# A change to a kernel

A Trainium2 kernel in raw Bass. Each change is traced through the code before it is run; then its result is given, and at the end why.

## The inputs

From the reference program:

~~~python
kernel_name = 'mk_gnn_resnorm_d4_gnn_r8_3999c7'
~~~

The reference program's inputs, by name, type and shape:

~~~text
x: float32 [6250, 96]
src: int32 [106250]
dst: int32 [106250]
edge_attr_17: float32 [106250, 17]
edge_attr_32: float32 [106250, 32]
L0_gnn_W1: float32 [96, 17]
L0_gnn_b1: float32 [96]
L0_gnn_W2: float32 [96, 96]
L0_gnn_b2: float32 [96]
L0_gnn_Ws: float32 [96, 96]
L0_gnn_bs: float32 [96]
L0_gnn_Wn: float32 [96, 96]
L0_gnn_bn: float32 [96]
L1_gnn_W1: float32 [96, 96]
L1_gnn_b1: float32 [96]
L1_gnn_W2: float32 [96, 96]
L1_gnn_b2: float32 [96]
L1_gnn_gn1_w: float32 [96]
L1_gnn_gn1_b: float32 [96]
L1_gnn_gn1_a: float32 [96]
L1_gnn_gn2_w: float32 [96]
L1_gnn_gn2_b: float32 [96]
L1_gnn_gn2_a: float32 [96]
L2_gnn_W1_msg: float32 [96, 96]
L2_gnn_W1_edge: float32 [32, 96]
L2_gnn_W1_root: float32 [96, 96]
L2_gnn_b1: float32 [96]
L2_gnn_W2_msg: float32 [96, 96]
L2_gnn_W2_edge: float32 [32, 96]
L2_gnn_W2_root: float32 [96, 96]
L2_gnn_b2: float32 [96]
L3_gnn_W_lin: float32 [96, 96]
L3_gnn_b_lin: float32 [96]
L3_gnn_W_root: float32 [96, 96]
L3_gnn_b_root: float32 [96]
~~~

## The kernel

This version passes the check below. Parts that the changes do not touch are left out, as marked.

~~~python
import concourse.bass as bass
from concourse import mybir
from contextlib import ExitStack
P = 128
D = 96
N = 6250
E = 106250
ED0, ED2 = 17, 32
EPS = 1e-5
TILE = 128
TPC = 4
CHUNK = TILE * TPC
SLOTS = 8
BUFS = 4
ROUNDS = SLOTS // BUFS
CPH = 2
HALVES = SLOTS // CPH
HALF = CHUNK * CPH
STEP = CHUNK * SLOTS
ITERS = -(-E // STEP)
EP = ITERS * STEP
GT = 5
GROUP = GT * P
PAIRS = -(-N // (2 * GROUP))
GROUPS = 2 * PAIRS
NP = GROUPS * GROUP
NT = GROUPS * GT
BLK = 256
# ... lines 29 to 34 stand in the diff
STACK2 = PARTS * ED2
FLAT0 = ED0 * STEP // P
FLAT2 = ED2 * STEP // P
AHEAD = 2
FILTER, SUM, MAX = "filter", "sum", "max"
PASSES = [FILTER, SUM, SUM, MAX, MAX, SUM]
(M_W2_0, M_WS_0, M_WN_0, M_W1_1, M_W2_1, M_MSG1, M_ROOT1, M_MSG2, M_ROOT2, M_LIN, M_ROOT3) = range(11)
MATS = 11
(C_B1_0, C_B2_0, C_B_1, C_B_2, C_W_1, C_W_2, C_G_1, C_G_2, C_A_1, C_A_2) = range(10)
NCOL = 10
BF16_MAX = 3.3895313892515355e38
def at_least(engine, semaphore, value):
    if isinstance(value, int) and value <= 0:
        return
    engine.wait_ge(semaphore, value)
def settle(engine, tally):
    engine.sem_inc(tally, 1)
def before(i, k, lag):
    return i - (lag > k), (k - lag) % SLOTS
def within(g):
    return not isinstance(g, int) or 0 <= g < GROUPS
def over_groups(engine, step):
    for g in range(2):
        step(g, 0, g)
    with engine.Fori(1, PAIRS - 1) as j:
        for h in range(2):
            step(2 * j + h, j, h)
    for g in range(GROUPS - 2, GROUPS + 2):
        step(g, g // 2, g % 2)
def earlier(j, h, lag):
    return (j - 1 if lag > h else j) if lag < 2 else j - 1, (h - lag) % 2
def build(nc, x, mats, cols, edge_w, part_of, eye, node_ids, src_idx, dst_shifted, blk_first, ea17, ea32, out):
    f32, bf16, i32 = mybir.dt.float32, mybir.dt.bfloat16, mybir.dt.int32
    ALU, ACT, AX = mybir.AluOpType, mybir.ActivationFunctionType, mybir.AxisListType
    with ExitStack() as ctx:
        def sb(name, shape, dt=f32):
            return ctx.enter_context(nc.sbuf_tensor(name, shape, dt))
        def sem(name):
            return ctx.enter_context(nc.semaphore(name))
# ... lines 74 to 82 left out
        x1 = dram("x1", (NP, D))
        h1 = dram("h1", (NP, D))
        x2 = dram("x2", (NP, D))
        t3 = dram("t3", (NP, D))
        c1 = dram("c1", (NP, D))
        t4 = dram("t4", (NP, D))
        x3 = dram("x3", (NP, D))
        t5 = dram("t5", (NP, D))
# ... lines 91 to 97 left out
        w_stack = sb("w_stack", [STACK0, D], bf16)
        eye_sb = sb("eye_sb", [P, P])
        ids_sb = sb("ids_sb", [P, SEARCHES + 1])
        eps_sb = sb("eps_sb", [P, 1])
        def mat(m):
# ... lines 103 to 119 stand in the diff
        cap_sb = sb("cap_sb", [P, COLS], bf16)
# ... lines 121 to 139 left out
        mask_dinv = sb("mask_dinv", [P, NT])
        idx = [sb(f"idx{h}", [P, CPH * TPC], i32) for h in range(HALVES)]
        flags = [sb(f"flags{h}", [D, HALF], bf16) for h in range(HALVES)]
        edge_in = [sb(f"edge_in{h}", [STACK0, HALF], bf16) for h in range(HALVES)]
# ... lines 144 to 146 left out
        hid = [sb(f"hid{b}", [D + 1, CHUNK]) for b in range(2)]
        msg = [sb(f"msg{b}", [P, TPC * D]) for b in range(2)]
# ... lines 149 to 158 stand in the diff
        u = sb("u", [P, GT, D])
        y = [sb(f"y{h}", [P, GT, D]) for h in range(2)]
# ... lines 161 to 168 stand in the diff
        gn_mv = sb("gn_mv", [D, 2])
# ... lines 170 to 172 left out
            return gn[:, c:c + 1]
# ... lines 174 to 186 stand in the diff
        s_dst_in = sem("s_dst_in")
# ... lines 188 to 208 left out
        s_w_part = sem("s_w_part")
# ... lines 210 to 215 stand in the diff
        s_gath = [sem(f"s_gath{k}") for k in range(SLOTS)]
        s_hid = sem("s_hid")
        s_relu = sem("s_relu")
        s_w = sem("s_w")
        s_msg = sem("s_msg")
        s_xt = sem("s_xt")
        s_scan = sem("s_scan")
# ... lines 223 to 252 stand in the diff
                    "conv": by_conv, "conv_ev": by_conv, "conv_bn": by_conv, "gn": GN_STEPS * (conv is not None),
                    "relu": GROUPS * finish,
                }
                self.start = {name: counts.get(name, 0) for name in adds}
                for name, n in adds.items():
# ... lines 258 to 280 stand in the diff
        @block.sync
        def _(sp):
            def edge_pass(q, kind):
# ... lines 284 to 313 left out
                def load_flags(i, h):
                    e0 = ((i - q * ITERS) * HALVES + h) * HALF
                    sp.dma_start(flags[h][:], flag_row[:, bass.ds(e0, HALF)].to_broadcast([D, HALF])).then_inc(s_flags[h], 16)
# ... lines 317 to 322 left out
                def load_idx_behind(i, h):
                    i, h = (i, h + 1) if h + 1 < HALVES else (i + 1, 0)
                    for k in range(h * CPH, (h + 1) * CPH):
# ... lines 326 to 348 stand in the diff
                    for b in range(AHEAD):
# ... lines 350 to 358 left out
                    sp.wait_ge(s_parts_out0, 16 * AHEAD)
# ... lines 360 to 364 left out
                    sp.dma_start(dst_f.rearrange("(p c) a -> p (c a)", p=P), dst_cur_f[:]).then_inc(s_flag_out, 16)
                    sp.wait_ge(s_flag_made, 3)
                    sp.dma_start(cap_row.rearrange("a (p c) -> (a p) c", p=P), cap_sb[:]).then_inc(s_flag_out, 16)
# ... lines 368 to 381 stand in the diff
                        settle(sp, s_tally_sp)
# ... lines 383 to 390 left out
                if q == 1:
                    store_parts2(ITERS - 1)
                    sp.wait_ge(s_parts_out2, 16 * ITERS)
            def counts_shifted():
# ... lines 395 to 399 left out
                sp.dma_start(cnt_prev[:].rearrange("p (g t) -> p g t", t=GT),
# ... lines 401 to 416 stand in the diff
                edge_pass(q, kind)
# ... lines 418 to 423 left out
        def _(pool):
# ... lines 425 to 450 left out
            def fetch(q, ph):
# ... lines 452 to 456 left out
                for g in range(GROUPS):
                    if g >= 2:
                        pool.wait_ge(step[taken], ph.after(taken, g - 1))
                    for t in range(GT):
                        pool.indirect_dma_start(agg[g % 2][:, t, :], None, scan_rows,
                                                bass.IndirectOffsetOnAxis(ap=end_i[:, g * GT + t:g * GT + t + 1], axis=0)
                                                ).then_inc(pair["fetched"][g % 2], 16)
            for q, kind in enumerate(PASSES):
                edge_pass(q, kind)
                fetch(q, PHASES[q][0])
                last = PHASES[q][-1]
                table = "tab_out" if last.table is not None else "new_out"
                for h in range(2):
                    pool.wait_ge(pair[table][h], 16 * last.after(table, PAIRS))
        @block.tensor
# ... lines 472 to 482 stand in the diff
                    pe.wait_ge(s_relu, n + 1)
                    at_least(pe, s_msg, n - 1)
                    for j in range(TPC):
                        m = nc.tensor.matmul(ps_w[b][:, j * D:(j + 1) * D], hid[b][:, j::TPC], mat(M_W2_0), start=True, stop=True)
                    m.then_inc(s_w, 1)
# ... lines 488 to 509 left out
                def backward(i, k):
                    n, b = i * SLOTS + k, k % 2
                    pe.wait_ge(s_scan, n + 1)
                    at_least(pe, s_evac, n - 1)
# ... lines 514 to 531 stand in the diff
                with pe.Fori(first + 1, last + 1) as i:
# ... lines 533 to 538 stand in the diff
            def transpose_tiles(dst, src, semaphore):
                for b, (a, e) in enumerate(TCUT):
                    for t in range(a, e):
                        m = nc.tensor.transpose(dst[b][0:D, (t - a) * P:(t - a + 1) * P], src[:, t, :], eye_sb[:])
                m.then_inc(semaphore, 1)
            def conv_phase(ph):
                def one(g, j, h):
                    if within(g):
                        pe.wait_ge(step["masked"], ph.after("masked", g + 1))
                        at_least(pe, step["agg_ev"], ph.after("agg_ev", g))
                        transpose_tiles(ps_t, aggm[h], step["agg_tr"])
                    if within(g - 1):
                        _, b = earlier(j, h, 1)
                        pe.wait_ge(step["agg_ev"], ph.after("agg_ev", g))
                        at_least(pe, step["conv_ev"], ph.after("conv_ev", g - 1))
                        for c in range(2):
                            m = nc.tensor.matmul(ps_c[c][0:D, 0:GROUP // 2], mat(ph.conv[0])[0:D, :],
# ... lines 556 to 577 stand in the diff
                    if ph.tmat is not None and within(g - 2):
                        pe.wait_ge(step[ph.made], ph.after(ph.made, g - 1))
                        at_least(pe, step["new_ev"], ph.after("new_ev", g - 2))
                        transpose_tiles(ps_t2, new[h], step["new_tr"])
                    if ph.wn is not None and within(g):
                        pe.wait_ge(step["masked"], ph.after("masked", g + 1))
                        at_least(pe, step["agg_ev"], ph.after("agg_ev", g))
                        transpose_tiles(ps_t, aggm[h], step["agg_tr"])
                    if (ph.finish or ph.wn is not None) and within(g - 1):
                        at_least(pe, step[ph.opening], ph.after(ph.opening, g - 2))
# ... lines 588 to 594 stand in the diff
                                m = nc.tensor.matmul(ps_z[b][:, t * D:(t + 1) * D], agg_t[b][:, t * P:(t + 1) * P], mat(ph.wn),
# ... lines 596 to 604 left out
                if ph.finish or ph.wn is not None or ph.tmat is not None:
                    over_groups(pe, one)
            pe.wait_ge(s_const, 96)
# ... lines 608 to 615 stand in the diff
                        conv_phase(ph)
# ... lines 617 to 619 left out
        def _(act):
            def edge_pass(q, kind):
                def hidden(i, k):
# ... lines 623 to 629 stand in the diff
                    at_least(act, s_rows_out[m], 16 * (i * ROUNDS + k // BUFS))
                    nc.scalar.activation(back[m][:], ps_back[b][:, 0:TPC * D], ACT.Copy).then_inc(s_evac, 1)
                    act.wait_ge(s_evac, n + 1)
# ... lines 633 to 645 stand in the diff
                    for k in range(SLOTS):
                        chunk(i, k, SLOTS)
                for k in range(SLOTS - lag, SLOTS):
                    backward(last, k)
            def evacuate(dst, banks, semaphore):
                for b, (a, e) in enumerate(TCUT):
                    m = nc.scalar.activation(dst[0:D, a * P:e * P], banks[b][0:D, 0:(e - a) * P], ACT.Copy)
                m.then_inc(semaphore, 1)
            def conv_phase(ph):
                def one(g, j, h):
                    if within(g):
# ... lines 657 to 661 left out
                        m.then_inc(step["agg_ev"], 1)
                    if within(g - 1):
                        act.wait_ge(step["conv"], ph.after("conv", g))
# ... lines 665 to 668 left out
                over_groups(act, one)
# ... lines 670 to 692 stand in the diff
                        at_least(act, step["z"], ph.after("z", g - 1))
                        evacuate(agg_t[h], ps_t, step["agg_ev"])
                    if ph.tmat is not None and within(g - 2):
                        act.wait_ge(step["new_tr"], ph.after("new_tr", g - 1))
# ... lines 697 to 713 stand in the diff
                        at_least(act, pair["tab_out"][h], 16 * ph.after("tab_out", j - 1))
                        if ph.tscale:
                            for t in range(GT):
                                m = nc.scalar.activation(tab[h][:, t, :], ps_tab[:, t * D:(t + 1) * D], ACT.Copy,
                                                         scale=dinv[:, bass.ds((g - 2) * GT + t, 1)])
# ... lines 719 to 721 left out
                over_groups(act, one)
# ... lines 723 to 730 stand in the diff
# ... lines 731 to 737 left out
        def _(dve):
            def make_flags():
                dve.wait_ge(s_dst_in, 48)
                nc.vector.tensor_tensor(keep_sb[:], dst_cur[:], dst_prev[:], ALU.is_equal).then_inc(s_flag_made, 1)
                nc.vector.tensor_copy(dst_cur_f[:], dst_cur[:]).then_inc(s_flag_made, 1)
                dve.wait_ge(s_flag_made, 2)
                nc.vector.tensor_scalar(cap_half[:], keep_sb[:], -0.5, BF16_MAX, ALU.add, ALU.mult).then_inc(s_flag_half, 1)
                dve.wait_ge(s_flag_half, 1)
# ... lines 746 to 753 stand in the diff
# ... lines 754 to 819 left out
            def edge_pass(q, kind):
                op0, op1 = (ALU.min, ALU.max) if kind == MAX else (ALU.mult, ALU.add)
                def filtered(i, k):
                    n, b = i * SLOTS + k, k % 2
                    dve.wait_ge(s_w, n + 1)
                    dve.wait_ge(s_gath[k], 16 * TPC * (i + 1))
                    at_least(dve, s_xt, n - 1)
                    nc.vector.tensor_tensor(msg[b][:], ps_w[b][:, 0:TPC * D], rows[k][:], ALU.mult).then_inc(s_msg, 1)
                def reduce(i, k):
                    n, h, b = i * SLOTS + k, k // CPH, k % 2
                    lo = (k % CPH) * CHUNK
                    dve.wait_ge(s_xt, n + 1)
                    dve.wait_ge(s_flags[h], 16 * (i + 1))
                    at_least(dve, s_back, n + 1 - BUFS)
                    at_least(dve, s_scan, n)
                    nc.vector.tensor_tensor_scan(out=scan[k % BUFS][:], data0=flags[h][:, lo:lo + CHUNK], data1=ps_x[b][0:D, :],
                                                 initial=scan[(k - 1) % BUFS][:, CHUNK - 1:CHUNK], op0=op0, op1=op1
# ... lines 837 to 845 stand in the diff
                def iteration(i, behind, more):
# ... lines 847 to 862 left out
                    if q == 0:
                        split_layer0(i + AHEAD, 0)
                iteration(first, 0, True)
# ... lines 866 to 871 stand in the diff
                at_least(dve, step["agg_tr"], ph.after("agg_tr", g - 1))
                nc.vector.tensor_tensor(aggm[h][:], agg[h][:],
                                        mask[:, bass.ds(g * GT, GT)].unsqueeze(2).to_broadcast([P, GT, D]),
                                        ALU.mult).then_inc(step["masked"], 1)
            def conv_phase(ph):
                def one(g, j, h):
                    if within(g):
                        masked(ph, g, j, h)
                    if within(g - 2):
                        dve.wait_ge(step["conv_ev"], ph.after("conv_ev", g - 1))
                        for c in range(2):
                            n0 = (g - 2) * GROUP + c * (GROUP // 2)
                            width = min(GROUP // 2, N - n0) if isinstance(g, int) else GROUP // 2
                            m = nc.vector.bn_stats(conv_stats[:, bass.ds(2 * (g - 2) + c, 1), :].rearrange("d a s -> d (a s)"),
                                                   conv[:, bass.ds(n0, width)])
                        m.then_inc(step["conv_bn"], 1)
# ... lines 888 to 904 left out
            def node_phase(ph):
                def chain(g, j, h):
# ... lines 907 to 910 left out
                    if ph.has_pre:
# ... lines 912 to 914 left out
                        else:
                            scale = mask if ph.scale is None else ph.scale
                            dve.wait_ge(pair["fetched"][h], 16 * GT * ph.after("fetched", j + 1))
# ... lines 918 to 922 left out
                        m.then_inc(step["pre"], 1)
                        dve.wait_ge(step["pre"], ph.after("pre", g + 1))
                        now = z[:]
# ... lines 926 to 956 stand in the diff
                    settle(dve, s_tally_dve)
                    for t in range(GT):
# ... lines 959 to 969 stand in the diff
                    if within(g - 1):
                        chain(g - 1, *earlier(j, h, 1))
# ... lines 972 to 974 left out
# ... lines 975 to 990 stand in the diff
# ... lines 991 to 1042 left out
~~~

## The check

Each version is built for the chip and then run in the instruction-level simulator with its race detector on. The run must end, and the outputs must be finite and agree with the reference within bounds. A version can fail by a data race, a semaphore race, a deadlock, NaN or inf, wrong values, a read of memory that it has not written, or a refusal by the build. The simulator fills memory that was never written with NaN and refuses most reads of bytes that still belong to an earlier tile. The race detector takes semaphore waits and drains, with what follows from them, as order. Queue order serves between TensorE's matmuls and transposes, except in the row-tile case below; on another engine it does not order a compute instruction's write after an earlier compute instruction's read, whatever the distance. It also counts as data races, when nothing orders them, two engines on one PSUM bank and 32-partition quadrant, reads included; two matmuls from different row tiles of one tiling mode into one bank and quadrant; and two Pool instructions in which different Q7 cores both read or both write the same 16 partitions, the cores being counted from each operand's start partition. A wait on an engine's compute instruction covers its earlier compute instructions. Most reads of SBUF or PSUM bytes last written under another tensor's name are refused, padding included.

## Change 1, to the kernel above

~~~diff
--- before.py
+++ after.py
@@ -29,6 +29,9 @@
 NBLK = EP // BLK
 SEARCHES = ROUNDS * ITERS
 assert SEARCHES >= NT
+ROOT_SLOTS = 2
+NT_ROOM = ROOT_SLOTS * ITERS
+assert NT_ROOM >= NT and SLOTS == 4 * ROOT_SLOTS
 COLS = EP // P
 PARTS = 3
 STACK0 = 6 * ED0
@@ -103,17 +106,21 @@
             return mats_sb[:, m * D:(m + 1) * D]
         def col(c):
             return cols_sb[:, c:c + 1]
-        node_room = sb("node_room", [P, NP])
-        conv = node_room[0:D, :]
-        root_all = node_room[:, 0:NT * D].rearrange("p (n d) -> p n d", d=D)
-        early_room = sb("early_room", [P, NT * D])
-        sum_all = early_room[:].rearrange("p (n d) -> p n d", d=D)
+        rows_a = sb("rows_a", [P, NT_ROOM, D])
+        room_b = sb("room_b", [P, NT_ROOM * D])
+        rows_b = room_b[:].rearrange("p (n d) -> p n d", d=D)
         lo = [COLS, 2 * COLS] + [2 * COLS + (b + 1) * FLAT0 for b in range(AHEAD + 1)]
-        dst_cur_f, cap_half = early_room[:, 0:lo[0]], early_room[:, lo[0]:lo[1]]
-        raw0 = [early_room[:, lo[1 + b]:lo[2 + b]] for b in range(AHEAD)]
-        rest0 = early_room[:, lo[1 + AHEAD]:lo[2 + AHEAD]]
-        raw2, rest2 = early_room[:, 0:FLAT2], early_room[:, FLAT2:2 * FLAT2]
-        assert max(lo[2 + AHEAD], 2 * FLAT2) <= NT * D
+        dst_cur_f, cap_half = room_b[:, 0:lo[0]], room_b[:, lo[0]:lo[1]]
+        raw0 = [room_b[:, lo[1 + b]:lo[2 + b]] for b in range(AHEAD)]
+        rest0 = room_b[:, lo[1 + AHEAD]:lo[2 + AHEAD]]
+        assert lo[2 + AHEAD] <= NT * D
+        room_c = sb("room_c", [P, NP])
+        root_all = room_c[:, 0:NT_ROOM * D].rearrange("p (n d) -> p n d", d=D)
+        conv = room_c[0:D, :]
+        raw2, rest2 = room_c[:, 0:FLAT2], room_c[:, FLAT2:2 * FLAT2]
+        assert NT_ROOM * D <= NP
+        root_in = sb("root_in", [P, D])
+        root_t = sb("root_t", [D + 1, P])
         dst_cur = sb("dst_cur", [P, COLS], i32)
         dst_prev = sb("dst_prev", [P, COLS], i32)
         keep_sb = sb("keep_sb", [P, COLS], bf16)
@@ -149,10 +156,8 @@
         scan = [sb(f"scan{k}", [D, CHUNK]) for k in range(BUFS)]
         back = [sb(f"back{k}", [P, TPC * D]) for k in range(BUFS)]
         agg = [sb(f"agg{h}", [P, GT, D]) for h in range(2)]
-        own = [sb(f"own{h}", [P, GT, D]) for h in range(2)]
-        res_all = sb("res_all", [P, NT, D])
         aggm = [sb(f"aggm{h}", [P, GT, D]) for h in range(2)]
-        own_t = [sb(f"own_t{h}", [D + 1, GROUP]) for h in range(2)]
+        relu_t = [sb(f"relu_t{h}", [D, GROUP]) for h in range(2)]
         agg_t = [sb(f"agg_t{h}", [D + 1, GROUP]) for h in range(2)]
         new_t = sb("new_t", [D + 1, GROUP])
         z = sb("z", [P, GT, D])
@@ -161,8 +166,8 @@
         stats = sb("stats", [P, GT, 6])
         mv = [sb(f"mv{h}", [P, GT, 2]) for h in range(2)]
         std = sb("std", [P, GT])
-        rstd = sb("rstd", [P, GT])
-        shift = sb("shift", [P, GT])
+        rstd_all = sb("rstd_all", [P, NT_ROOM])
+        shift_all = sb("shift_all", [P, NT_ROOM])
         new = [sb(f"new{h}", [P, GT, D]) for h in range(2)]
         tab = [sb(f"tab{h}", [P, GT, D]) for h in range(2)]
         conv_stats = sb("conv_stats", [D, 2 * GROUPS, 6])
@@ -174,13 +179,15 @@
         bank = [ctx.enter_context(nc.psum_tensor(f"bank{b}", [P, 512], f32)) for b in range(8)]
         ps_x = [bank[0], bank[1]]
         ps_back = [bank[2], bank[3]]
-        ps_hid = [bank[4], bank[5]]
+        ps_hid = bank[4]
         ps_w = [bank[6], bank[7]]
         ps_t = [bank[0], bank[1]]
         ps_t2 = [bank[2], bank[3]]
         ps_z = [bank[4], bank[5]]
         ps_tab = bank[6]
         ps_c = [bank[6], bank[7]]
+        ps_root_t = bank[5][0:D, 0:P]
+        ps_root = bank[5][:, P:P + D]
         TCUT = [(0, 4), (4, GT)]
         s_const = sem("s_const")
         s_ones = sem("s_ones")
@@ -210,6 +217,11 @@
         s_w_stack = sem("s_w_stack")
         s_res = sem("s_res")
         s_sum = sem("s_sum")
+        s_root_in = sem("s_root_in")
+        s_root_tr = sem("s_root_tr")
+        s_root_ev = sem("s_root_ev")
+        s_root = sem("s_root")
+        s_root_out = sem("s_root_out")
         s_idx = [sem(f"s_idx{h}") for h in range(HALVES)]
         s_flags = [sem(f"s_flags{h}") for h in range(HALVES)]
         s_edge = [sem(f"s_edge{h}") for h in range(HALVES)]
@@ -223,30 +235,30 @@
         s_back = sem("s_back")
         s_evac = sem("s_evac")
         s_rows_out = [sem(f"s_rows_out{k}") for k in range(BUFS)]
-        s_tally_sp, s_tally_pool, s_tally_dve = (sem(f"s_tally_{e}") for e in ("sp", "pool", "dve"))
+        s_tally_sp, s_tally_pool, s_tally_act, s_tally_dve = (sem(f"s_tally_{e}") for e in ("sp", "pool", "act", "dve"))
         GN_STEPS = 9
-        pair = {name: [sem(f"n_{name}{h}") for h in range(2)] for name in ("fetched", "own", "new_out", "tab_out")}
+        pair = {name: [sem(f"n_{name}{h}") for h in range(2)] for name in ("fetched", "new_out", "tab_out")}
         step = {name: sem("n_" + name) for name in (
-            "masked", "agg_tr", "agg_ev", "own_tr", "own_ev", "root", "root_ev", "z", "pre", "u", "y", "bn", "mv", "std",
+            "masked", "agg_tr", "agg_ev", "z", "pre", "u", "y", "bn", "mv", "std",
             "rstd", "shift", "new", "new_tr", "new_ev", "tab", "tab_ev", "conv", "conv_ev", "conv_bn", "gn", "relu")}
         counts = {}
         class NodePhase:
-            def __init__(self, root=None, conv=None, wn=None, finish=False, act=None, norm=False, out=None, table=None,
-                         tmat=None, tscale=False, rest=None, scale=None, chain=(None,), made=None):
-                self.root, self.conv, self.wn, self.finish, self.act, self.norm = root, conv, wn, finish, act, norm
+            def __init__(self, conv=None, wn=None, finish=False, act=None, norm=False, out=None, table=None,
+                         tmat=None, tscale=False, rest=None, keep=None, keep_step=None, scale=None, chain=(None,), made=None):
+                self.conv, self.wn, self.finish, self.act, self.norm = conv, wn, finish, act, norm
                 self.out, self.table, self.tmat, self.tscale, self.rest, self.scale = out, table, tmat, tscale, rest, scale
                 self.has_pre, self.has_u = "pre" in chain, "u" in chain
                 self.opening, self.closing = chain[0], chain[-1]
                 self.made = made
-                self.fetches = root is None and not finish
+                self.keep, self.keep_step = keep, keep_step
+                self.fetches = not finish
                 self.masks = conv is not None or wn is not None
-                by_root, by_conv, by_mask = GROUPS * (root is not None), GROUPS * (conv is not None), GROUPS * self.masks
+                by_conv, by_mask = GROUPS * (conv is not None), GROUPS * self.masks
                 by_norm, by_table, rows_made = GROUPS * norm, GROUPS * (tmat is not None), out is not None
                 adds = {
-                    "fetched": PAIRS * self.fetches, "own": PAIRS * (root is not None),
+                    "fetched": PAIRS * self.fetches,
                     "new_out": PAIRS * rows_made, "tab_out": PAIRS * (table is not None),
                     "masked": by_mask, "agg_tr": by_mask, "agg_ev": by_mask,
-                    "own_tr": by_root, "own_ev": by_root, "root": by_root, "root_ev": by_root,
                     "z": GROUPS * (finish or wn is not None), "pre": GROUPS * self.has_pre, "u": GROUPS * self.has_u,
                     "y": by_norm, "bn": by_norm, "mv": by_norm, "std": by_norm, "rstd": by_norm, "shift": by_norm,
                     "new": by_norm, "new_tr": by_table, "new_ev": by_table, "tab": by_table, "tab_ev": by_table,
@@ -258,23 +270,22 @@
                     counts[name] = self.start[name] + n
             def after(self, name, n):
                 return self.start[name] + n
-        r0 = NodePhase(root=(x, M_WS_0))
-        n0 = NodePhase(wn=M_WN_0, act="relu", norm=True, rest=res_all, out=x1, chain=("pre", "y"), made="new")
+        n0 = NodePhase(wn=M_WN_0, act="relu", norm=True, rest=rows_a, keep=rows_b, keep_step="new", out=x1,
+                       chain=("pre", "y"), made="new")
         n1 = NodePhase(conv=(M_W1_1, C_B_1, C_W_1, C_G_1, C_A_1))
-        f1 = NodePhase(finish=True, rest=res_all, out=h1, chain=("u",), made="u")
+        f1 = NodePhase(finish=True, rest=rows_b, keep=rows_a, keep_step="u", out=h1, chain=("u",), made="u")
         n2 = NodePhase(conv=(M_W2_1, C_B_2, C_W_2, C_G_2, C_A_2))
-        f2 = NodePhase(finish=True, norm=True, rest=sum_all, out=x2, table=t3, tmat=M_MSG1, chain=("y",), made="new")
-        r3 = NodePhase(root=(x2, M_ROOT1))
-        n3 = NodePhase(act="leaky", out=c1, table=t4, tmat=M_MSG2, chain=("pre", "u"), made="u")
-        r4 = NodePhase(root=(c1, M_ROOT2))
-        n4 = NodePhase(act="leaky", norm=True, rest=res_all, out=x3, table=t5, tmat=M_LIN, tscale=True,
+        f2 = NodePhase(finish=True, norm=True, rest=rows_a, keep=rows_b, keep_step="y", table=t3, tmat=M_MSG1,
+                       chain=("y",), made="new")
+        n3 = NodePhase(act="leaky", keep=rows_a, keep_step="u", table=t4, tmat=M_MSG2, chain=("pre", "u"), made="u")
+        n4 = NodePhase(act="leaky", norm=True, rest=rows_b, keep=rows_b, keep_step="y", table=t5, tmat=M_LIN, tscale=True,
                        chain=("pre", "u", "y"), made="new")
-        r5 = NodePhase(root=(x3, M_ROOT3))
-        n5 = NodePhase(act="relu", norm=True, rest=res_all, out=out, scale=mask_dinv, chain=("pre", "y"), made="new")
-        ROOTS = [r0, None, None, r3, r4, r5]
+        n5 = NodePhase(act="relu", norm=True, rest=rows_b, keep=rows_a, keep_step="new", out=out, scale=mask_dinv,
+                       chain=("pre", "y"), made="new")
         PHASES = [[n0], [n1, f1], [n2, f2], [n3], [n4], [n5]]
-        RESIDUALS = [(x, res_all), (x1, res_all), (h1, sum_all), (x2, res_all), None, (x3, res_all)]
-        residual_count = [sum(r is not None for r in RESIDUALS[:q + 1]) for q in range(len(PASSES))]
+        ROOTS = [(rows_a, M_WS_0, False), None, None, (rows_b, M_ROOT1, True), (rows_a, M_ROOT2, False), (rows_b, M_ROOT3, True)]
+        def root_start(q):
+            return NT_ROOM * sum(r is not None for r in ROOTS[:q])
         def group_rows(table, g):
             return table[bass.ds(g * GROUP, GROUP), :].rearrange("(p t) d -> p t d", p=P)
         block = ctx.enter_context(nc.Block())
@@ -326,23 +337,6 @@
                         at_least(sp, s_gath[k], 16 * TPC * i)
                     settle(sp, s_tally_sp)
                     load_idx(i, h)
-                def load_node_rows():
-                    if RESIDUALS[q] is not None:
-                        source, target = RESIDUALS[q]
-                        sp.dma_start(target[:].rearrange("p (g t) d -> p g (t d)", t=GT),
-                                     source.rearrange("(g p t) d -> p g (t d)", p=P, t=GT)).then_inc(s_res, 16)
-                    if ROOTS[q] is None:
-                        return
-                    ph, rows_dram = ROOTS[q], ROOTS[q].root[0]
-                    def load_group(g, h):
-                        sp.dma_start(own[h][:], group_rows(rows_dram, g)).then_inc(pair["own"][h], 16)
-                    def one(g, j, h):
-                        if within(g) and within(g + 2):
-                            sp.wait_ge(step["own_tr"], ph.after("own_tr", g + 1))
-                            load_group(g + 2, h)
-                    for h in range(2):
-                        load_group(h, h)
-                    over_groups(sp, one)
                 if q == 0:
                     for h in range(HALVES):
                         load_idx(0, h)
@@ -368,14 +362,14 @@
                     sp.wait_ge(s_flag_out, 48)
                     for h in range(HALVES):
                         load_flags(0, h)
-                    load_node_rows()
+                    sp.dma_start(rows_a[:, 0:NT, :].rearrange("p (g t) d -> p g (t d)", t=GT),
+                                 x.rearrange("(g p t) d -> p g (t d)", p=P, t=GT)).then_inc(s_res, 16)
                     load_idx_behind(0, HALVES - 1)
                 else:
                     for h in range(HALVES):
                         load_half(q * ITERS, h)
                     if q == 1:
                         load_raw2(0)
-                    load_node_rows()
                 with sp.Fori(q * ITERS + 1, (q + 1) * ITERS) as i:
                     if q == 0:
                         sp.wait_ge(s_parts_out0, 16 * i + 16)
@@ -401,16 +395,20 @@
                              cnt_row[0, 0:NP].rearrange("(g p t) -> p g t", p=P, t=GT)).then_inc(s_prev_in, 16)
             def node_phase(ph):
                 def one(g, j, h):
-                    if within(g - 1):
+                    if ph.out is not None and within(g - 1):
                         _, b = earlier(j, h, 1)
                         sp.wait_ge(step[ph.made], ph.after(ph.made, g))
-                        sp.dma_start(group_rows(ph.out, g - 1), new[b][:]).then_inc(pair["new_out"][b], 16)
+                        settle(sp, s_tally_sp)
+                        sp.dma_start(group_rows(ph.out, g - 1),
+                                     ph.keep[:, bass.ds((g - 1) * GT, GT), :].rearrange("p t d -> p (t d)")
+                                     ).then_inc(pair["new_out"][b], 16)
                     if ph.table is not None and within(g - 2):
                         sp.wait_ge(step["tab_ev"], ph.after("tab_ev", g - 1))
                         sp.dma_start(group_rows(ph.table, g - 2), tab[h][:]).then_inc(pair["tab_out"][h], 16)
                 over_groups(sp, one)
                 for h in range(2):
-                    sp.wait_ge(pair["new_out"][h], 16 * ph.after("new_out", PAIRS))
+                    if ph.out is not None:
+                        sp.wait_ge(pair["new_out"][h], 16 * ph.after("new_out", PAIRS))
                     if ph.table is not None:
                         sp.wait_ge(pair["tab_out"][h], 16 * ph.after("tab_out", PAIRS))
             for q, kind in enumerate(PASSES):
@@ -472,11 +470,11 @@
         def _(pe):
             def edge_pass(q, kind):
                 def hidden(i, k):
-                    n, h, b = i * SLOTS + k, k // CPH, k % 2
+                    n, h = i * SLOTS + k, k // CPH
                     lo = (k % CPH) * CHUNK
                     pe.wait_ge(s_edge[h], 16 * PARTS * (i + 1))
-                    at_least(pe, s_relu, n - 1)
-                    nc.tensor.matmul(ps_hid[b][0:D, :], w_stack[:], edge_in[h][:, lo:lo + CHUNK],
+                    at_least(pe, s_relu, n)
+                    nc.tensor.matmul(ps_hid[0:D, :], w_stack[:], edge_in[h][:, lo:lo + CHUNK],
                                      start=True, stop=True).then_inc(s_hid, 1)
                 def filters(i, k):
                     n, b = i * SLOTS + k, k % 2
@@ -514,18 +512,31 @@
                     for j in range(TPC):
                         m = nc.tensor.transpose(ps_back[b][:, j * D:(j + 1) * D], scan[k % BUFS][:, j::TPC], eye_sb[0:D, 0:D])
                     m.then_inc(s_back, 1)
+                def root_step(i, k):
+                    m, at = k // 4, k % 4
+                    n = root_start(q) + ROOT_SLOTS * (i - q * ITERS) + m
+                    if at == 1:
+                        pe.wait_ge(s_root_in, n + 1)
+                        at_least(pe, s_root_out, n)
+                        nc.tensor.transpose(ps_root_t, root_in[:], eye_sb[:]).then_inc(s_root_tr, 1)
+                    if at == 3:
+                        pe.wait_ge(s_root_ev, n + 1)
+                        nc.tensor.matmul(ps_root, root_t[:], mat(ROOTS[q][1]), start=True, stop=True).then_inc(s_root, 1)
                 def chunk(i, k, behind):
                     if kind == FILTER:
                         hidden(i, k)
                         if behind >= 1:
-                            forward(*before(i, k, 1))
-                        filters(i, k)
+                            filters(*before(i, k, 1))
                         if behind >= 2:
-                            backward(*before(i, k, 2))
+                            forward(*before(i, k, 2))
+                        if behind >= 3:
+                            backward(*before(i, k, 3))
                     else:
                         forward(i, k)
                         if behind >= 1:
                             backward(*before(i, k, 1))
+                    if ROOTS[q] is not None:
+                        root_step(i, k)
                 first, last = q * ITERS, (q + 1) * ITERS - 1
                 for k in range(SLOTS):
                     chunk(first, k, k)
@@ -533,6 +544,9 @@
                     for k in range(SLOTS):
                         chunk(i, k, SLOTS)
                 if kind == FILTER:
+                    filters(last, SLOTS - 1)
+                    forward(last, SLOTS - 2)
+                    backward(last, SLOTS - 3)
                     forward(last, SLOTS - 1)
                     backward(last, SLOTS - 2)
                 backward(last, SLOTS - 1)
@@ -556,22 +570,6 @@
                                                  agg_t[b][0:D, c * GROUP // 2:(c + 1) * GROUP // 2], start=True, stop=True)
                         m.then_inc(step["conv"], 1)
                 over_groups(pe, one)
-            def root_phase(ph):
-                def one(g, j, h):
-                    if within(g):
-                        pe.wait_ge(pair["own"][h], 16 * ph.after("own", j + 1))
-                        at_least(pe, step["own_ev"], ph.after("own_ev", g))
-                        transpose_tiles(ps_t, own[h], step["own_tr"])
-                    if within(g - 1):
-                        _, b = earlier(j, h, 1)
-                        pe.wait_ge(step["own_ev"], ph.after("own_ev", g))
-                        at_least(pe, step["root_ev"], ph.after("root_ev", g - 2))
-                        for t in range(GT):
-                            m = nc.tensor.matmul(ps_z[b][:, t * D:(t + 1) * D], own_t[b][:, t * P:(t + 1) * P], mat(ph.root[1]),
-                                                 start=True, stop=True)
-                        m.then_inc(step["root"], 1)
-                over_groups(pe, one)
-                pe.wait_ge(step["root_ev"], ph.after("root_ev", GROUPS))
             def node_phase(ph):
                 def one(g, j, h):
                     _, b = earlier(j, h, 1)
@@ -588,7 +586,7 @@
                         if ph.finish:
                             pe.wait_ge(step["relu"], ph.after("relu", g))
                             for t in range(GT):
-                                m = nc.tensor.transpose(ps_z[b][:, t * D:(t + 1) * D], own_t[b][0:D, t::GT], eye_sb[0:D, 0:D])
+                                m = nc.tensor.transpose(ps_z[b][:, t * D:(t + 1) * D], relu_t[b][:, t::GT], eye_sb[0:D, 0:D])
                         else:
                             pe.wait_ge(step["agg_ev"], ph.after("agg_ev", g))
                             for t in range(GT):
@@ -608,8 +606,6 @@
             pe.wait_ge(s_ones, 1)
             pe.wait_ge(s_w_stack, PARTS)
             for q, kind in enumerate(PASSES):
-                if ROOTS[q] is not None:
-                    root_phase(ROOTS[q])
                 edge_pass(q, kind)
                 for ph in PHASES[q]:
                     if ph.conv is not None:
@@ -623,7 +619,7 @@
                     n, b = i * SLOTS + k, k % 2
                     act.wait_ge(s_hid, n + 1)
                     at_least(act, s_w, n - 1)
-                    nc.scalar.activation(hid[b][0:D, :], ps_hid[b][0:D, :], ACT.Relu, bias=col(C_B1_0)).then_inc(s_relu, 1)
+                    nc.scalar.activation(hid[b][0:D, :], ps_hid[0:D, :], ACT.Relu, bias=col(C_B1_0)).then_inc(s_relu, 1)
                 def backward(i, k):
                     n, b, m = i * SLOTS + k, k % 2, k % BUFS
                     act.wait_ge(s_back, n + 1)
@@ -633,13 +629,40 @@
                     e0 = (i - q * ITERS) * STEP + k * CHUNK
                     act.dma_start(scan_rows[bass.ds(e0, CHUNK), :].rearrange("(p j) d -> p (j d)", p=P), back[m][:]
                                   ).then_inc(s_rows_out[m], 16)
-                lag = 2 if kind == FILTER else 1
+                def root_step(i, k):
+                    m, at = k // 4, k % 4
+                    rows_of, _, norm_due = ROOTS[q]
+                    tile = ROOT_SLOTS * (i - q * ITERS) + m
+                    n = root_start(q) + tile
+                    here = rows_of[:, bass.ds(tile, 1), :].rearrange("p a d -> p (a d)")
+                    if at == 0:
+                        if norm_due:
+                            scale, bias = rstd_all[:, bass.ds(tile, 1)], shift_all[:, bass.ds(tile, 1)]
+                            nc.scalar.activation(root_in[:], here, ACT.Identity, bias=bias, scale=scale).then_inc(s_root_in, 1)
+                            act.wait_ge(s_root_in, n + 1)
+                            settle(act, s_tally_act)
+                            nc.scalar.activation(here, here, ACT.Identity, bias=bias, scale=scale)
+                        else:
+                            nc.scalar.activation(root_in[:], here, ACT.Copy).then_inc(s_root_in, 1)
+                    if at == 2:
+                        act.wait_ge(s_root_tr, n + 1)
+                        nc.scalar.activation(root_t[0:D, :], ps_root_t, ACT.Copy).then_inc(s_root_ev, 1)
+                    if at == 3:
+                        act.wait_ge(s_root, n + 1)
+                        settle(act, s_tally_act)
+                        nc.scalar.activation(root_all[:, bass.ds(tile, 1), :].rearrange("p a d -> p (a d)"), ps_root, ACT.Copy
+                                             ).then_inc(s_root_out, 1)
+                lag = 3 if kind == FILTER else 1
                 def chunk(i, k, behind):
                     if kind == FILTER:
                         hidden(i, k)
                     if behind >= lag:
                         backward(*before(i, k, lag))
+                    if ROOTS[q] is not None:
+                        root_step(i, k)
                 first, last = q * ITERS, (q + 1) * ITERS - 1
+                if q == 0:
+                    act.wait_ge(s_res, 16)
                 for k in range(SLOTS):
                     chunk(first, k, k)
                 with act.Fori(first + 1, last + 1) as i:
@@ -670,23 +693,11 @@
                 act.wait_ge(step["gn"], ph.after("gn", 4))
                 nc.scalar.activation(gcol(G_STD), gcol(G_VAR), ACT.Sqrt, bias=eps_sb[0:D, :]).then_inc(step["gn"], 1)
                 act.wait_ge(step["gn"], ph.after("gn", GN_STEPS))
-            def root_phase(ph):
-                def one(g, j, h):
-                    if within(g):
-                        act.wait_ge(step["own_tr"], ph.after("own_tr", g + 1))
-                        at_least(act, step["root"], ph.after("root", g - 1))
-                        evacuate(own_t[h], ps_t, step["own_ev"])
-                    if within(g - 1):
-                        _, b = earlier(j, h, 1)
-                        act.wait_ge(step["root"], ph.after("root", g))
-                        nc.scalar.activation(root_all[:, bass.ds((g - 1) * GT, GT), :].rearrange("p t d -> p (t d)"),
-                                             ps_z[b][:, 0:GT * D], ACT.Copy).then_inc(step["root_ev"], 1)
-                over_groups(act, one)
             def node_phase(ph):
                 def one(g, j, h):
                     if ph.finish and within(g):
                         at_least(act, step["z"], ph.after("z", g - 1))
-                        nc.scalar.activation(own_t[h][0:D, :], conv[:, bass.ds(g * GROUP, GROUP)], ACT.Relu,
+                        nc.scalar.activation(relu_t[h][:], conv[:, bass.ds(g * GROUP, GROUP)], ACT.Relu,
                                              bias=gcol(G_SHIFT), scale=gcol(G_SCALE)).then_inc(step["relu"], 1)
                     if ph.wn is not None and within(g):
                         act.wait_ge(step["agg_tr"], ph.after("agg_tr", g + 1))
@@ -697,17 +708,19 @@
                         at_least(act, step["tab"], ph.after("tab", g - 2))
                         evacuate(new_t, ps_t2, step["new_ev"])
                     if ph.norm and within(g - 1):
-                        i, b = earlier(j, h, 1)
+                        _, b = earlier(j, h, 1)
                         act.wait_ge(step["mv"], ph.after("mv", g))
                         at_least(act, step["rstd"], ph.after("rstd", g - 1))
                         nc.scalar.activation(std[:], mv[b][:, :, 1], ACT.Sqrt, bias=eps_sb[:]).then_inc(step["std"], 1)
                         act.wait_ge(step["shift"], ph.after("shift", g))
-                        at_least(act, pair["new_out"][b], 16 * ph.after("new_out", i))
                         if ph.tmat is not None:
                             at_least(act, step["new_tr"], ph.after("new_tr", g - 2))
+                        settle(act, s_tally_act)
                         for t in range(GT):
-                            m = nc.scalar.activation(new[b][:, t, :], y[b][:, t, :], ACT.Identity,
-                                                     bias=shift[:, t:t + 1], scale=rstd[:, t:t + 1])
+                            n = bass.ds((g - 1) * GT + t, 1)
+                            target = ph.keep[:, n, :].rearrange("p a d -> p (a d)") if ph.keep_step == "new" else new[b][:, t, :]
+                            source = ph.keep[:, n, :].rearrange("p a d -> p (a d)") if ph.keep_step == "y" else y[b][:, t, :]
+                            m = nc.scalar.activation(target, source, ACT.Identity, bias=shift_all[:, n], scale=rstd_all[:, n])
                         m.then_inc(step["new"], 1)
                     if ph.tmat is not None and within(g - 2):
                         act.wait_ge(step["tab"], ph.after("tab", g - 1))
@@ -723,8 +736,6 @@
             act.wait_ge(s_const, 96)
             act.wait_ge(s_ones, 1)
             for q, kind in enumerate(PASSES):
-                if ROOTS[q] is not None:
-                    root_phase(ROOTS[q])
                 edge_pass(q, kind)
                 if q == 0:
                     act.wait_ge(s_deg1, 1)
@@ -746,8 +757,10 @@
                 nc.vector.tensor_scalar(cap_sb[:], cap_half[:], 2.0, None, ALU.mult).then_inc(s_flag_made, 1)
                 nc.vector.memset(zero_sb[:], 0.0)
                 nc.vector.memset(scan[BUFS - 1][:], 0.0)
+                for t in (rows_a[:, NT:NT_ROOM, :], rows_b[:, NT:NT_ROOM, :], rstd_all[:, NT:NT_ROOM], shift_all[:, NT:NT_ROOM]):
+                    nc.vector.memset(t, 0.0)
                 nc.vector.memset(eps_sb[:], EPS)
-                for t in (*own_t, *agg_t, new_t, *hid):
+                for t in (*agg_t, new_t, root_t, *hid):
                     m = nc.vector.memset(t[D:D + 1, :], 1.0)
                 m.then_inc(s_ones, 1)
                 nc.vector.tensor_copy(first_f[:], first_i[:]).then_inc(s_first_f, 1)
@@ -837,9 +850,10 @@
                                                  ).then_inc(s_scan, 1)
                 def chunk(i, k, behind):
                     if kind == FILTER:
-                        filtered(i, k)
                         if behind >= 1:
-                            reduce(*before(i, k, 1))
+                            filtered(*before(i, k, 1))
+                        if behind >= 2:
+                            reduce(*before(i, k, 2))
                     else:
                         reduce(i, k)
                 first, last = q * ITERS, (q + 1) * ITERS - 1
@@ -866,6 +880,8 @@
                 with dve.Fori(first + 1, last + 1) as i:
                     iteration(i, SLOTS, True)
                 if kind == FILTER:
+                    filtered(last, SLOTS - 1)
+                    reduce(last, SLOTS - 2)
                     reduce(last, SLOTS - 1)
             def masked(ph, g, j, h):
                 dve.wait_ge(pair["fetched"][h], 16 * GT * ph.after("fetched", j + 1))
@@ -926,31 +942,36 @@
                     if ph.has_u:
                         if ph.norm:
                             at_least(dve, step["y"], ph.after("y", g))
+                        target = u[:] if ph.norm else ph.keep[:, tiles, :]
+                        if ph.finish:
+                            nc.vector.tensor_tensor(target, now, ph.rest[:, tiles, :], ALU.add).then_inc(step["u"], 1)
                         else:
-                            at_least(dve, pair["new_out"][h], 16 * ph.after("new_out", j))
-                            if ph.tmat is not None:
+                            m = nc.vector.scalar_tensor_tensor(out=target, in0=now, scalar=0.01, in1=now,
+                                                               op0=ALU.mult, op1=ALU.max)
+                            if ph.tmat is not None and not ph.norm:
                                 at_least(dve, step["new_tr"], ph.after("new_tr", g - 1))
-                        target = u if ph.norm else new[h]
-                        if ph.finish:
-                            nc.vector.tensor_tensor(target[:], now, ph.rest[:, tiles, :], ALU.add).then_inc(step["u"], 1)
-                        else:
-                            nc.vector.scalar_tensor_tensor(out=target[:], in0=now, scalar=0.01, in1=now,
-                                                           op0=ALU.mult, op1=ALU.max).then_inc(step["u"], 1)
+                                m = nc.vector.scalar_tensor_tensor(out=new[h][:], in0=now, scalar=0.01, in1=now,
+                                                                   op0=ALU.mult, op1=ALU.max)
+                            m.then_inc(step["u"], 1)
                         dve.wait_ge(step["u"], ph.after("u", g + 1))
                         now = u[:]
                     if not ph.norm:
                         return
                     at_least(dve, step["new"], ph.after("new", g - 1))
+                    target = ph.keep[:, tiles, :] if ph.keep_step == "y" else y[h][:]
                     if ph.act == "relu":
-                        m = nc.vector.scalar_tensor_tensor(out=y[h][:], in0=now, scalar=0.0, in1=ph.rest[:, tiles, :],
+                        m = nc.vector.scalar_tensor_tensor(out=target, in0=now, scalar=0.0, in1=ph.rest[:, tiles, :],
                                                            op0=ALU.max, op1=ALU.add)
                     else:
-                        m = nc.vector.tensor_tensor(y[h][:], now, ph.rest[:, tiles, :], ALU.add)
+                        m = nc.vector.tensor_tensor(target, now, ph.rest[:, tiles, :], ALU.add)
                     m.then_inc(step["y"], 1)
                     dve.wait_ge(step["y"], ph.after("y", g + 1))
                     at_least(dve, step["mv"], ph.after("mv", g))
+                    settle(dve, s_tally_dve)
                     for t in range(GT):
-                        m = nc.vector.bn_stats(stats[:, t, :], y[h][:, t, :])
+                        source = (ph.keep[:, bass.ds(g * GT + t, 1), :].rearrange("p a d -> p (a d)") if ph.keep_step == "y"
+                                  else y[h][:, t, :])
+                        m = nc.vector.bn_stats(stats[:, t, :], source)
                     m.then_inc(step["bn"], 1)
                     at_least(dve, step["std"], ph.after("std", g - 1))
                     dve.wait_ge(step["bn"], ph.after("bn", g + 1))
@@ -959,11 +980,10 @@
                         m = nc.vector.bn_aggr(mv[h][:, t, :], stats[:, t, :])
                     m.then_inc(step["mv"], 1)
                     dve.wait_ge(step["std"], ph.after("std", g + 1))
-                    at_least(dve, step["new"], ph.after("new", g))
-                    nc.vector.reciprocal(rstd[:], std[:]).then_inc(step["rstd"], 1)
+                    nc.vector.reciprocal(rstd_all[:, tiles], std[:]).then_inc(step["rstd"], 1)
                     dve.wait_ge(step["rstd"], ph.after("rstd", g + 1))
-                    nc.vector.scalar_tensor_tensor(out=shift[:], in0=mv[h][:, :, 0], scalar=-1.0, in1=rstd[:],
-                                                   op0=ALU.mult, op1=ALU.mult).then_inc(step["shift"], 1)
+                    nc.vector.scalar_tensor_tensor(out=shift_all[:, tiles], in0=mv[h][:, :, 0], scalar=-1.0,
+                                                   in1=rstd_all[:, tiles], op0=ALU.mult, op1=ALU.mult).then_inc(step["shift"], 1)
                 def one(g, j, h):
                     if ph.masks and within(g):
                         masked(ph, g, j, h)
@@ -975,16 +995,18 @@
             make_flags()
             split_weights()
             for q, kind in enumerate(PASSES):
-                if RESIDUALS[q] is not None and RESIDUALS[q][1] is sum_all:
-                    dve.wait_ge(s_res, 16 * residual_count[q])
-                    nc.vector.tensor_tensor(sum_all[:], sum_all[:], res_all[:], ALU.add).then_inc(s_sum, 1)
+                if q == 2:
+                    for h in range(2):
+                        dve.wait_ge(pair["new_out"][h], 16 * f1.after("new_out", PAIRS))
+                    nc.vector.tensor_tensor(rows_a[:], rows_a[:], rows_b, ALU.add).then_inc(s_sum, 1)
                 edge_pass(q, kind)
                 if q == 0:
                     count_in_block(ITERS - 1, ROUNDS - 1)
                     make_ends()
-                dve.wait_ge(s_res, 16 * residual_count[q])
                 if q == 2:
                     dve.wait_ge(s_sum, 1)
+                if ROOTS[q] is not None:
+                    dve.wait_ge(s_root_out, root_start(q + 1))
                 for ph in PHASES[q]:
                     if ph.conv is not None:
                         conv_phase(ph)
~~~

### Trace

**Step 1. The diff, hunk by hunk.**
- Constants: `ROOT_SLOTS = 2`, `NT_ROOM`, two asserts.
- SBUF rooms: `node_room`, `early_room` become `rows_a`, `room_b` (`rows_b`, `raw0`, `rest0`, `dst_cur_f`, `cap_half`) and `room_c` (`root_all`, `conv`, `raw2`, `rest2`); adds `root_in`, `root_t`.
- Tiles: `own`, `res_all`, `own_t` go; `relu_t` comes; `rstd`, `shift` become `rstd_all`, `shift_all`.
- PSUM: `ps_hid` is bank 4 alone; bank 5 takes `ps_root_t`, `ps_root`.
- Semaphores: five `s_root_*`, `s_tally_act`; the `own` and root counters go.
- Phases: `keep`, `keep_step`; `ROOTS` now names row rooms; `RESIDUALS` goes.
- SP: `load_node_rows` goes, one load of `x`; rows leave from `ph.keep`.
- PE, ACT, DVE: filter pipeline one chunk deeper; `root_step` per chunk on PE and ACT; root phases go.
- DVE: memsets of tails, new targets, the sum at `q == 2`, wait on `s_root_out`.

**Step 2. Sizes.** STEP = 4096, ITERS = 26, NP = 6400, NT = 50, `NT_ROOM` = 52, so both asserts hold. COLS = 832 and FLAT0 = 544 give `lo` ending at 3296, under 4800. `NT_ROOM * D` = 4992, under 6400. Removed words per partition: 6400+4800+960+4800+1280+10 = 18250. Added: 4992+4992+6400+96+128+1280+104 = 17992. The total shrinks.

**Step 3. Does the deeper filter pipeline block?** At chunk n PE runs hidden(n), filters(n-1), forward(n-2), backward(n-3). Hidden(n) waits `s_relu` ≥ n, the read of the one `ps_hid` bank by chunk n-1. That relu needs `s_w` ≥ n-2, which filters(n-3) gave two chunks before. Filters(n-1) needs `s_msg` ≥ n-2, from filtered(n-3) in DVE's chunk n-2. Filtered(n-1) needs `s_xt` ≥ n-2, so forward(n-3), in PE's chunk n-1. No backward edge appears.

The last trip ends with PE at filters 206, forward 205, backward 204. The tail issues filters 207, forward 206, backward 205, forward 207, backward 206, backward 207. DVE's tail is filtered 207, reduce 206, reduce 207; ACT's is backward 205, 206, 207. Every chunk occurs once. The SP reload waits are partly left out.

**Step 4. Does `root_step` interlock?** Tile n: ACT at chunk 0 increments `s_root_in`; PE at 1 waits n+1 and `s_root_out` ≥ n; ACT at 2 waits `s_root_tr`; PE at 3 waits `s_root_ev`; ACT at 3 waits `s_root`. PE's chunk-2 work precedes its chunk-3 wait, so ACT's hidden(2) can complete. In SUM or MAX passes ACT's backward(k-1) needs PE's backward(k-1), issued before PE's `root_step` of chunk k. Counts start at 0, 52, 104, 156, and each pass adds exactly 52. Trip 25 uses tiles 50 and 51. No cycle forms.

**Step 5. Bank 5.** The transpose writes columns 0–127 and the matmul columns 128–223. The Trainium skill's PSUM page counts any two engines on one bank and quadrant as colliding, so disjoint columns would not help. `pe.wait_ge(s_root_ev, n + 1)` ends ACT's first read before the matmul, and `at_least(pe, s_root_out, n)` ends the second before the next transpose. Entering pass 3, could DVE still read `ps_z` from `f2`? PE's table transpose waited `new`, which follows `y` for the last group. On leaving a pass, `dve.wait_ge(s_root_out, root_start(q + 1))` precedes `masked`, hence PE's next `ps_z` write.

**Step 6. `root_in`, `root_t`.** ACT overwrites `root_in` after it waited `s_root_tr` of the previous tile, and `root_t` after `s_root`. Row 96 of `root_t` is set to 1.0 before `s_ones`. Shapes: [128,96] transposes to [96,128]; [97,128] against the matrix slice yields [128,96].

**Step 7. First reads of the rows.** `x` fills tiles 0–49 and ACT waits `s_res` 16. Tiles 50 and 51 come from a DVE memset ahead of `s_ones`, which ACT waits for. The rstd and shift tails are zero too, so tail tiles stay finite. DVE's read of `rows_a` in `n0` follows `s_root_out`, which follows ACT's wait on the load.

**Step 8. Sharing in `room_b` and `room_c`.** ACT writes `rows_b` in `n0` after `mv`, which is behind all of DVE's pass-0 work on `raw0` and `rest0`. SP read `dst_cur_f` to the end, by `s_flag_out` 48, before loading flags. `load_raw2(0)` in pass 1 lands on `root_all`; SP has waited all of `n0`'s `new_out`, each behind `pre`, the reader. Conv writes in `n1` follow `masked`, behind DVE's pass-1 splitting. In pass 3 ACT writes `root_all` over `conv` that ACT itself read in `f2`: queue order would not do, but relu leads to `z`, `mv` and `shift`, which ACT waits for even for group 9.

**Step 9. Residual values and in-place writes.** `rows_b` holds x1, `rows_a` gets h1 in `f1`, and pass 2 adds them after both `new_out` waits, matching the old h1 + x1. `f2` writes pre-norm y over `rows_b`; `dve.wait_ge(s_sum, 1)` closes that. Pass 3 normalises `rows_b` in place after the wait on `s_root_in`. `n4` reads it as its residual after `s_root_out`, which covers ACT's earlier write even though that write increments nothing. Its y replaces `rows_b` tile for tile. Pass 5 normalises again, and `n5` reads x3. `rstd_all` is rewritten only after those passes.

**Step 10. `n3`.** It writes `rows_a`, then `new[h]` after `new_tr` ≥ g-1; `u` rides on the second write. ACT reads `rows_a` in pass 4 after waiting `tab`, which lies behind `new_tr` and `u`. `n5` writes `rows_a` after that read, ordered by `s_root_tr`.

**Step 11. Is the outgoing DMA legal?** `group_rows` gives [128,5,96], while the source is rearranged to [128,480]. Element count (480 per partition) and order agree, partitions lie in dim 0, so bytes land rightly. Whether the builder demands equal ranks no printed line shows, and the Trainium skill does not say. This stays a risk, not a finding.

**Step 12. Waits with the removed blocks.** No printed line still uses `own`, `root_ev` or `residual_count`. Phases without `out` add no `new_out`, and SP skips their wait. Pool waits `tab_out` or `new_out` as made.

**Step 13. Weighing.** No fault was found. The riskiest new access is the in-place normalisation of `rows_b`, closed by `act.wait_ge(s_root_in, n + 1)` before it and `s_root_out` after it. The two doubts are the unequal ranks in SP's store and the unseen reload waits. The forecast is a pass.

Verdict before the run: it passes the check (chance of passing: 66 in 100).

### Result

The version passed the check.

## Why change 1 passed

A near version failed with a data race:

~~~text
PsumBankConflict: PSUM bank conflict (core 0): DVE READ(bank6) and the earlier PE WRITE(bank6) both use PSUM bank 6, partitions 0-31, and nothing orders them: the earlier instruction is PE instruction #7 and engine DVE is only synchronized with PE instructions through #6.
Prior Instruction I-3879 :  PE Matmult wait:S[s_root_in]>=1 out=[dt.float32@bank6_set+384:[[512, 96], [1, 128]]] in=[dt.float32@eye_sb_set:[[128, 128], [1, 128]], dt.float32@root_in_set:[[96, 128], [1, 96]]] start_tensor_calc=True stop_tensor_calc=True is_transpose=True tile_size=(128, 128) tile_position=(0, 0)  update:S[s_root_tr]++1
[cut]
~~~

From that version to this one (the hunks that bear on the fault; one other is left out):

~~~diff
--- before.py
+++ after.py
@@ -180,5 +180,5 @@
         ps_x = [bank[0], bank[1]]
         ps_back = [bank[2], bank[3]]
-        ps_hid = [bank[4], bank[5]]
+        ps_hid = bank[4]
         ps_w = [bank[6], bank[7]]
         ps_t = [bank[0], bank[1]]
@@ -187,6 +187,6 @@
         ps_tab = bank[6]
         ps_c = [bank[6], bank[7]]
-        ps_root_t = bank[6][0:D, TPC * D:TPC * D + P]
-        ps_root = bank[7][:, TPC * D:TPC * D + D]
+        ps_root_t = bank[5][0:D, 0:P]
+        ps_root = bank[5][:, P:P + D]
         TCUT = [(0, 4), (4, GT)]
         s_const = sem("s_const")
@@ -471,9 +471,9 @@
             def edge_pass(q, kind):
                 def hidden(i, k):
-                    n, h, b = i * SLOTS + k, k // CPH, k % 2
+                    n, h = i * SLOTS + k, k // CPH
                     lo = (k % CPH) * CHUNK
                     pe.wait_ge(s_edge[h], 16 * PARTS * (i + 1))
-                    at_least(pe, s_relu, n - 1)
-                    nc.tensor.matmul(ps_hid[b][0:D, :], w_stack[:], edge_in[h][:, lo:lo + CHUNK],
+                    at_least(pe, s_relu, n)
+                    nc.tensor.matmul(ps_hid[0:D, :], w_stack[:], edge_in[h][:, lo:lo + CHUNK],
                                      start=True, stop=True).then_inc(s_hid, 1)
                 def filters(i, k):
@@ -518,9 +518,8 @@
                     if at == 1:
                         pe.wait_ge(s_root_in, n + 1)
-                        at_least(pe, s_root_ev, n)
+                        at_least(pe, s_root_out, n)
                         nc.tensor.transpose(ps_root_t, root_in[:], eye_sb[:]).then_inc(s_root_tr, 1)
                     if at == 3:
                         pe.wait_ge(s_root_ev, n + 1)
-                        at_least(pe, s_root_out, n)
                         nc.tensor.matmul(ps_root, root_t[:], mat(ROOTS[q][1]), start=True, stop=True).then_inc(s_root, 1)
                 def chunk(i, k, behind):
@@ -621,5 +620,5 @@
                     act.wait_ge(s_hid, n + 1)
                     at_least(act, s_w, n - 1)
-                    nc.scalar.activation(hid[b][0:D, :], ps_hid[b][0:D, :], ACT.Relu, bias=col(C_B1_0)).then_inc(s_relu, 1)
+                    nc.scalar.activation(hid[b][0:D, :], ps_hid[0:D, :], ACT.Relu, bias=col(C_B1_0)).then_inc(s_relu, 1)
                 def backward(i, k):
                     n, b, m = i * SLOTS + k, k % 2, k % BUFS
~~~

The easiest place to break was the bank for the root step, which runs inside the edge passes. Here `ps_root_t = bank[5][0:D, 0:P]` and `ps_root = bank[5][:, P:P + D]` sit in a bank that `ps_hid = bank[4]` leaves free. The cost is paid by `at_least(pe, s_relu, n)`, which makes each `hidden` await the previous relu. Bank 5 then has only PE and ACT in an edge pass, alternating through `s_root_ev` and `s_root_out`.

The near version put the transpose in `bank[6]`, behind the filter columns. Its message names I-3879, which waits on `s_root_in` and writes bank 6 at +384. PE issues two `hidden` matmuls and four filter matmuls first, six in all, so the transpose is #7. The DVE read is likely `filtered` of chunk 0: `dve.wait_ge(s_w, n + 1)` covers PE only through #6. The message's rule is bank and quadrant, not bytes; the PSUM page also reports collisions at disjoint columns. The near `ps_root` in `bank[7]` likely had a bank conflict too, with ACT: no printed wait puts ACT's read of it before `filters` of chunk 3 writes that bank (not run).

On a chip. No chip run of this version is shown, and a pass in the simulator leaves that open.

The trace in hindsight. Step 5 decided it: it applied the rule of one bank and quadrant to bank 5 and closed it with `pe.wait_ge(s_root_ev, n + 1)` and `at_least(pe, s_root_out, n)`; step 3 covered the single `ps_hid`. No step's argument proved false here; step 1 miscounts, since the constants hunk adds one assert with two conditions, not two asserts. Step 13 ranked the in-place normalisation as riskiest, while the near run broke at the bank choice.

The result settles step 11's doubt about ranks in SP's store and step 13's about the unseen reload waits, for build and simulator. Steps 5 and 8 rest partly on left-out readers of `ps_z` and `root_all`, and step 3 on left-out `forward` lines. The removed and added sums, 18250 and 17992 words, recount correctly.

To carry over. When a matmul or transpose is slipped into an existing pipeline, list every engine that uses its PSUM bank in that phase and find the wait for each pair, because disjoint columns of one bank and quadrant still conflict.
